# A change to a kernel

A Trainium2 kernel in raw Bass. Each change is traced through the code before it is run; then its result is given, and at the end why.

## The inputs

The reference program's inputs, by name, type and shape:

~~~text
L0_attn_x: float32 [4, 512, 256]
L0_attn_Wqkv: float32 [256, 768]
L0_attn_bqkv: float32 [768]
L0_attn_Wout: float32 [256, 256]
L0_attn_bout: float32 [256]
L0_ffn_gate_w: float32 [8, 256]
L0_ffn_gate_b: float32 [8]
L0_ffn_w1: float32 [8, 512, 256]
L0_ffn_b1: float32 [8, 512]
L0_ffn_w2: float32 [8, 256, 256]
L0_ffn_b2: float32 [8, 256]
L1_attn_Wq: float32 [256, 256]
L1_attn_bq: float32 [256]
L1_attn_Wk: float32 [128, 256]
L1_attn_bk: float32 [128]
L1_attn_Wv: float32 [128, 256]
L1_attn_bv: float32 [128]
L1_attn_Wo: float32 [256, 256]
L1_attn_bo: float32 [256]
L1_attn_rand_matrix: float32 [8, 16]
L1_ffn_W1: float32 [1024, 256]
L1_ffn_W2: float32 [256, 1024]
L1_ffn_W3: float32 [1024, 256]
~~~

## The kernel

This version passes the check below. Parts that the changes do not touch are left out, as marked.

~~~python
from contextlib import ExitStack
import numpy as np
import concourse.bass as bass
from concourse import mybir
ALU = mybir.AluOpType
ACT = mybir.ActivationFunctionType
F32 = mybir.dt.float32
F32R = mybir.dt.float32r
U32 = mybir.dt.uint32
I32 = mybir.dt.int32
AX_X = mybir.AxisListType.X
P = 128
BATCH, SEQ, D = 4, 512, 256
TOKENS = BATCH * SEQ
TILES = TOKENS // P
BATCH_P = P // BATCH
BT = SEQ // P
KC = D // P
EPS = 1e-5
E, I = 8, 256
IC = I // P
HID = 1024
HC = HID // P
H, HD = 16, 16
HALF = HD // 2
HKV = 8
# ... lines 27 to 36 left out
def f32(ap):
    return ap.bitcast(F32)
class Shared:
    pass
# ... lines 41 to 50 left out
class Norm:
# ... lines 52 to 59 left out
        self.turned = s("turned")
        self.hi_done = s("hi_done")
        self.lo_done = s("lo_done")
    def slot(self, b):
        return b % self.slots if isinstance(b, int) else 0
    def stats(self, dve, b, x_block):
        nc, g, q = self.nc, self.g, self.slot(b)
        for i in range(BT):
            last = nc.vector.bn_stats(g.bn6[:, q, i, :], x_block(i))
        last.then_inc(self.stats_done, 1)
        dve.wait_ge(self.stats_done, 1)
        dve.wait_ge(self.stats_done, b + 1)
        for i in range(BT):
            last = nc.vector.bn_aggr(g.bn2[:, q, i, :], g.bn6[:, q, i, :])
        last.then_inc(self.var_done, 1)
    def rstd(self, pool, b):
        nc, g, q = self.nc, self.g, self.slot(b)
        pool.wait_ge(self.var_done, b + 1)
        nc.gpsimd.tensor_tensor(g.var_eps[:, q, :], g.bn2[:, q, :, 1], g.eps[:, 0:BT], ALU.add) \
            .then_inc(self.eps_done, 1)
        pool.wait_ge(self.eps_done, b + 1)
        nc.gpsimd.tensor_tensor(g.rstd[:, q, :], g.var_eps[:, q, :], g.neg_half[:, 0:BT], ALU.pow) \
            .then_inc(self.rstd_done, 1)
    def normalise(self, dve, b, x_block):
        nc, g, q = self.nc, self.g, self.slot(b)
        dve.wait_ge(self.rstd_done, b + 1)
        if not isinstance(b, int) or b >= self.slots:
            dve.wait_ge(self.turned, b - self.slots + 1)
        for i in range(BT):
            last = nc.vector.tensor_scalar(g.xn[:, q, i, :], x_block(i), g.bn2[:, q, i, 0:1],
                                           g.rstd[:, q, i:i + 1], ALU.subtract, ALU.mult)
        last.then_inc(self.xn_done, 1)
    def turn(self, pe, b, banks):
        nc, g, q = self.nc, self.g, self.slot(b)
        pe.wait_ge(self.xn_done, b + 1)
        if not isinstance(b, int) or b >= self.slots:
            pe.wait_ge(self.lo_done, b - self.slots + 1)
        for k in range(KC):
            for i in range(BT):
                last = nc.tensor.transpose(g.ps[:, banks + k, i * P:(i + 1) * P],
                                           g.xn[:, q, i, k * P:(k + 1) * P], g.ident[:, :])
        last.then_inc(self.turned, 1)
    def high(self, act, b, banks, xt_hi):
        act.wait_ge(self.turned, b + 1)
        self.nc.scalar.activation(xt_hi, self.g.ps[:, banks:banks + KC, :], ACT.Copy) \
            .then_inc(self.hi_done, 1)
    def low(self, dve, b, banks, xt_hi, xt_lo):
        dve.wait_ge(self.hi_done, b + 1)
        self.nc.vector.tensor_tensor(xt_lo, self.g.ps[:, banks:banks + KC, :], f32(xt_hi),
                                     ALU.subtract).then_inc(self.lo_done, 1)
def program(nc, ins, out):
    with ExitStack() as ctx:
        sb = lambda n, shape, dt=F32: ctx.enter_context(nc.sbuf_tensor(n, shape, dt))
        sem = lambda n: ctx.enter_context(nc.semaphore(n))
        g = Shared()
        g.ps = ctx.enter_context(nc.psum_tensor("ps", [P, 8, 512], F32))
        g.x = sb("x", [P, TILES, D])
        g.turned_dram = [nc.dram_tensor(f"x_turned{n}", (TOKENS, D), F32, kind="Internal").ap() for n in range(2)]
        g.ident = sb("ident", [P, P])
# ... lines 119 to 123 left out
        g.rstd = sb("rstd", [P, BATCH, BT])
# ... lines 125 to 132 left out
        g.row = sb("row", [P, 1])
# ... lines 134 to 146 left out
        one = KC * HID * 4
        ahead = lambda n, q, shape: nc.alloc_sbuf_tensor_at(f"{n}{q % 2}", shape, F32R, offset=nc.sbuf_top - (q + 1) * one)
        g.w3 = [ahead("w3_", q, [P, KC, HID]) for q in (0, 1)]
        g.w2 = [ahead("w2_", q, [P, HC, D]) for q in (2, 3)]
        experts_stage(nc, g, ins, 1, None)
# ... lines 152 to 160 stand in the diff
    return rows.rearrange("(p a) d -> p a d", a=TILES)
def by_heads(rows, b):
    return rows[b * SEQ:(b + 1) * SEQ, :].rearrange("(h q) d -> q h d", h=TILES)
def x_of(g):
    return lambda b: (lambda i: g.x[:, b * BT + i, :])
class Region:
    def __init__(self, nc, ctx, name, size):
        self.nc, self.name = nc, name
        self.base = self.at = nc.sbuf_base
        self.end = self.base + size
        ctx.enter_context(nc.sbuf_tensor(name, [P, size // 4], F32))
    def __call__(self, name, shape, dt=F32):
        tensor = self.nc.alloc_sbuf_tensor_at(f"{self.name}_{name}", shape, dt, offset=self.at)
        self.at += -(-4 * int(np.prod(shape[1:])) // 32) * 32
        assert self.at <= self.end, (self.name, name, self.at - self.end)
        return tensor
    def again(self):
        self.at = self.base
def constants(nc, pool, g, done):
# ... lines 180 to 189 left out
    nc.gpsimd.iota(g.ahead[:, :], [[1, P]], base=0, channel_multiplier=-1, **exact).then_inc(done, 1)
    pool.wait_ge(done, 1)
    nc.gpsimd.tensor_scalar(g.strict[:, :], g.ahead[:, :], 0.0, None, ALU.is_gt)
    nc.gpsimd.tensor_scalar(g.minus_low[:, :], g.row[:, :], float(LO_ROW), -1.0, ALU.is_ge, ALU.mult).then_inc(done, 1)
    pool.wait_ge(done, 2)
    nc.gpsimd.tensor_scalar(g.row_e[:, :], g.minus_low[:, :], float(LO_ROW), None, ALU.mult).then_inc(done, 1)
    pool.wait_ge(done, 3)
    nc.gpsimd.tensor_tensor(g.row_e[:, :], g.row_e[:, :], g.row[:, :], ALU.add).then_inc(done, 1)
def experts_stage(nc, g, ins, which, x_dram):
    with ExitStack() as ctx:
        tag = f"moe{which}"
        sb = lambda n, shape, dt=F32: ctx.enter_context(nc.sbuf_tensor(f"{tag}_{n}", shape, dt))
        sem = Semaphores(nc, ctx, tag)
# ... lines 203 to 209 left out
        iota = sb("iota", [P, E])
# ... lines 211 to 242 left out
        g.xn = wide("xn", [P, BATCH, BT, D])
# ... lines 244 to 248 left out
        xt = [narrow(f"xt{q}", [P, 2, KC, SEQ], F32R) for q in range(2)]
# ... lines 250 to 267 left out
        pool_const, hi_split, lo_split, zeroed = sem("pool_const"), sem("hi_split"), sem("lo_split"), sem("zeroed")
# ... lines 269 to 284 left out
        norm = Norm(nc, sem, g, "norm", BATCH)
# ... lines 286 to 302 left out
        x_block = x_of(g)
        @block.sync
        def _(sp):
            if which == 0:
                for b in range(BATCH):
                    sp.dma_start(g.x[:, b * BT:(b + 1) * BT, :], x_dram[:, b * BT:(b + 1) * BT, :]) \
                        .then_inc(x_here[b], 16)
                    if b == 0:
                        sp.dma_start(g.ident[:, :], ins["ident"]).then_inc(consts, 16)
            sp.dma_start(gate_w[:, :, :], ins["gate_w"]).then_inc(small_here, 16)
            sp.dma_start(gate_b[:, :], ins["gate_b"].rearrange("(a e) -> a e", a=1).partition_broadcast(P)) \
                .then_inc(small_here, 16)
            sp.dma_start(iota[:, :], ins["iota"]).then_inc(small_here, 16)
            sp.wait_ge(zeroed, 1)
            for r in (0, LO_ROW):
                sp.dma_start(b2_src[r:r + E, :], ins["b2"]).then_inc(b2_here, 16)
            sp.dma_start(b1_all[:, :, :], ins["moe"].rearrange("e p n -> p e n")[:, :, REC_W1 + REC_W2:REC]) \
                .then_inc(b1_here, 16)
            def record(e):
                sp.dma_start(f32(w[1][:, e, :]), ins["moe"][e][:, 0:REC_W1 + REC_W2]).then_inc(rec_here[e], 16)
            for e in range(E // 2):
                record(e)
            for b in range(BATCH):
                sp.wait_ge(norm.xn_done, b + 1)
                sp.dma_start(by_tiles(g.xn_dram[:, :], b), g.xn[:, b, :, :]).then_inc(xn_stored, 16)
# ... lines 328 to 334 left out
            if which == 1:
                sp.dma_start(w3_raw[:, :, :], ins["w3"]).then_inc(w3_here, 16)
# ... lines 337 to 345 left out
        def _(pool):
# ... lines 347 to 349 left out
            nc.gpsimd.memset(b2_src[:, :], 0.0).then_inc(zeroed, 1)
# ... lines 351 to 380 left out
        def _(pe):
# ... lines 382 to 438 left out
            def turn(j):
                pe.wait_ge(gathered[j % 2], 32 * (j // 2 + 1))
                for i in range(2):
                    for k in range(KC):
                        last = nc.tensor.transpose(x_bank(j)[:, (i * KC + k) * P:(i * KC + k + 1) * P],
                                                   xs[:, j % 2, i, k * P:(k + 1) * P], g.ident[:, :])
                last.then_inc(x_turned, 1)
# ... lines 446 to 506 left out
        def _(act):
            def high(e):
                act.wait_ge(rec_here[e], 16)
                nc.scalar.activation(w[0][:, e, :], f32(w[1][:, e, :]), ACT.Copy).then_inc(hi_split, 1)
# ... lines 511 to 584 left out
        def _(dve):
            def low(b):
                norm.low(dve, b, 4 + 2 * (b % 2), xt[0][:, b % 2, :, :], xt[1][:, b % 2, :, :])
            def stats(b):
                if which == 0:
                    dve.wait_ge(x_here[b], 16)
                norm.stats(dve, b, x_block(b))
# ... lines 592 to 793 left out
def attention_stage(nc, g, ins):
    with ExitStack() as ctx:
        sb = lambda n, shape, dt=F32: ctx.enter_context(nc.sbuf_tensor(f"att_{n}", shape, dt))
        sem = Semaphores(nc, ctx, "att")
        xn = sb("xn", [P, BT, D])
        xt = [sb(f"xt{q}", [P, KC, SEQ], F32R) for q in range(2)]
        ct = [sb(f"ct{q}", [P, KC, SEQ], F32R) for q in range(2)]
        b_row = sb("b_row", [P, 3 * D], F32R)
        bout = sb("bout", [P, D])
# ... lines 803 to 822 left out
        consts, zeroed, ready, cleared = sem("consts"), sem("zeroed"), sem("ready"), sem("cleared")
# ... lines 824 to 826 left out
        a_done, b_done, rot_done, hi_done, lo_done = (
# ... lines 828 to 833 left out
        ct_ps, chi_done, clo_done, out_ps, x_biased, x_added = (
            sem("ct_ps"), sem("chi_done"), sem("clo_done"), sem("out_ps"), sem("x_biased"), sem("x_added"))
        x_stored, x_turned = sem("x_stored"), sem("x_turned")
        norm = Norm(nc, sem, g, "norm", BATCH)
# ... lines 838 to 847 left out
        def _(sp):
            row = lambda ap: ap.rearrange("(a n) -> a n", a=1)
# ... lines 850 to 866 left out
        def _(pool):
# ... lines 868 to 892 left out
            def low(n):
                pool.wait_ge(hi_done, n + 1)
                b, i = n // BT, n % BT
                halves = rot[:, n % 2, :].rearrange("p (s h d) -> p s h d", s=2, d=HD)
                for s, (stack, hi, lo) in enumerate(((q_stack, 0, 1), (k_stack, 0, 2))):
                    last = nc.gpsimd.tensor_tensor(stack[:, b % 2, i, :, lo * HD:(lo + 1) * HD], halves[:, s, :, :],
                                                   f32(stack[:, b % 2, i, :, hi * HD:(hi + 1) * HD]), ALU.subtract)
                last.then_inc(lo_done, 1)
            def keep_causal(t):
                w, step = t // STEPS, t % STEPS
                pool.wait_ge(exp_done, 2 * t + 2)
                for j in SHIFTED[step]:
                    block = probs[:, w % 3, :, part(j):part(j) + P]
                    last = nc.gpsimd.affine_select(block, block, [[0, 2], [1, P]], ALU.is_ge, 0.0, base=0,
                                                   channel_multiplier=-1)
# ... lines 908 to 1160 left out
        def _(act):
# ... lines 1162 to 1179 left out
            def high(b, i):
                n = 4 * b + i
                act.wait_ge(rot_done, n + 1)
                if b >= 2:
                    act.wait_ge(q2_ps, PAIR * (b - 1))
                halves = rot[:, n % 2, :].rearrange("p (s h d) -> p s h d", s=2, d=HD)
                cols = lambda stack: stack[:, b % 2, i, :, :].rearrange("p h (c d) -> p h c d", d=HD)
                twice = lambda s: halves[:, s, :, :].unsqueeze(2).to_broadcast([P, H, 2, HD])
                nc.scalar.activation(cols(q_stack)[:, :, 0:3:2, :], twice(0), ACT.Copy)
                nc.scalar.activation(cols(k_stack)[:, :, 0:2, :], twice(1), ACT.Copy).then_inc(hi_done, 1)
# ... lines 1190 to 1278 left out
        def _(dve):
            tiles = lambda b: (lambda i: g.x[:, b * BT + i, :])
            def normalise(b):
                dve.wait_ge(norm.rstd_done, b + 1)
                if b:
                    dve.wait_ge(xt_ps, 2 * b)
                for i in range(BT):
                    last = nc.vector.tensor_scalar(xn[:, i, :], g.x[:, b * BT + i, :], g.bn2[:, b, i, 0:1],
                                                   g.rstd[:, b, i:i + 1], ALU.subtract, ALU.mult)
                last.then_inc(xn_done, 1)
# ... lines 1289 to 1292 left out
            def rope_a(n):
                dve.wait_ge(qk_out, n + 1)
                if n >= 2:
                    dve.wait_ge(lo_done, n - 1)
# ... lines 1297 to 1338 left out
            def add(b, half, bank):
# ... lines 1340 to 1342 left out
                nc.vector.tensor_tensor(rows, rows, g.ps[:, bank, :], ALU.add).then_inc(x_added, 1)
# ... lines 1344 to 1346 left out
            nc.vector.scalar_tensor_tensor(out=b_row[:, :], in0=f32(b_hi[:, :]), scalar=g.minus_low[:, :],
                                           in1=b_src[:, :], op0=ALU.mult, op1=ALU.add).then_inc(b_row_done, 1)
# ... lines 1349 to 1412 left out
                normalise_sums(BATCH - 1, i, i)
            low_context(BATCH - 1, 0, 5)
# ... lines 1415 to 1421 stand in the diff
        sem = Semaphores(nc, ctx, tag)
        g.xn = sb("xn", [P, 2, BT, D])
        xt = [sb(f"xt{q}", [P, 2, KC, SEQ], F32R) for q in range(2)]
        sig = sb("sig", [P, 2, SEQ])
        gated = sb("gated", [P, 2, SEQ])
        y = sb("y", [P, 2, SEQ])
        yhi = sb("yhi", [P, 4, SEQ], F32R)
        ylo = sb("ylo", [P, 4, SEQ], F32R)
# ... lines 1430 to 1438 stand in the diff
        pair = lambda b: 4 + 2 * (b % 2)
        block = ctx.enter_context(nc.Block())
        @block.sync
        def _(sp):
# ... lines 1443 to 1448 stand in the diff
                    sp.wait_ge(x_added, m + 1)
                    tiles = slice(m * BT, (m + 1) * BT)
                    for b in range(BATCH):
                        sp.dma_start(by_heads(rows, b)[:, tiles, :], g.x[b * BATCH_P:(b + 1) * BATCH_P, tiles, :]) \
                            .then_inc(stored, 16)
# ... lines 1454 to 1462 stand in the diff
        @block.tensor
        def _(pe):
            def turn(b):
                if b >= 2:
                    pe.wait_ge(x_added, b - 1)
                norm.turn(pe, b, pair(b))
            def first(n):
# ... lines 1470 to 1472 left out
                if c == 0:
                    pe.wait_ge(norm.lo_done, b + 1)
# ... lines 1475 to 1481 left out
            def second(n):
                b, c = n // HC, n % HC
                pe.wait_ge(ylo_done, n + 1)
                for i in range(BT):
                    o = g.ps[:, pair(b) + i // 2, (i % 2) * D:(i % 2 + 1) * D]
                    at = slice(i * P, (i + 1) * P)
                    for q, (a, w) in enumerate(((yhi, 0), (yhi, 1), (ylo, 0))):
                        last = nc.tensor.matmul(o, a[:, n % 4, at], g.w2[w][:, c, :],
# ... lines 1490 to 1502 stand in the diff
        @block.scalar
        def _(act):
# ... lines 1505 to 1509 left out
            def high(n):
                act.wait_ge(y_done, n + 1)
# ... lines 1512 to 1518 stand in the diff
                if n + 1 < UNITS:
                    sigmoid(n + 1)
                high(n)
                if which == 0 and n == UNITS - HC:
                    act.wait_ge(raw_here, 32)
                    for raw, w in zip(raws, (g.lqkv, g.lout)):
# ... lines 1525 to 1530 stand in the diff
                dve.wait_ge(sig_done, n + 1)
                if n >= 2:
                    dve.wait_ge(y_done, n - 1)
                nc.vector.tensor_tensor(gated[:, n % 2, :], g.ps[:, bank(n, 0), :], sig[:, n % 2, :], ALU.mult) \
# ... lines 1535 to 1541 left out
            def low(n):
                dve.wait_ge(yhi_done, n + 1)
                nc.vector.tensor_tensor(ylo[:, n % 4, :], y[:, n % 2, :], f32(yhi[:, n % 4, :]), ALU.subtract) \
                    .then_inc(ylo_done, 1)
            def add(b):
                dve.wait_ge(second_done, HC * (b + 1))
                for i in range(BT):
                    x = g.x[:, b * BT + i, :]
                    last = nc.vector.scalar_tensor_tensor(
# ... lines 1551 to 1559 stand in the diff
                b, c = n // HC, n % HC
                if n + 1 < UNITS:
                    gate(n + 1)
                low(n)
# ... lines 1564 to 1567 left out
                if c == 1 and b + 1 < BATCH:
                    norm.stats(dve, b + 1, x_block(b + 1))
                if c == 2 and b + 1 < BATCH:
# ... lines 1571 to 1578 stand in the diff
    N2 = QK * ANG
    V0 = 256
    GROUPS = BATCH
    LEAD = 8
    RING = (0, 1, 7)
    TWO_PI = 2.0 * np.pi
    ROUND = 1.5 * 2.0 ** 23
    with ExitStack() as ctx:
        sb = lambda n, shape, dt=F32: ctx.enter_context(nc.sbuf_tensor(f"fea_{n}", shape, dt))
# ... lines 1588 to 1605 stand in the diff
        turns = sb("turns", [P, 2, QKH, HALF])
        whole = sb("whole", [P, 2, QKH, HALF])
        rest = sb("rest", [P, 2, QKH, HALF])
        apart = sb("apart", [P, 3, HKV, H, HALF])
        sums = sb("sums", [P, 2, HKV, H])
# ... lines 1611 to 1620 stand in the diff
        apart_done, sin_done, sin2_done = sem("apart_done"), sem("sin_done"), sem("sin2_done")
# ... lines 1622 to 1628 stand in the diff
        STEPS = range(-LEAD, TILES + 3)
        def front(s):
            n = s + LEAD
            return (n // BT, n % BT) if n // BT < GROUPS else (None, None)
# ... lines 1633 to 1655 stand in the diff
                sp.dma_start(g.x[b * BATCH_P:(b + 1) * BATCH_P, :, :], by_heads(g.turned_dram[1], b)) \
# ... lines 1657 to 1677 stand in the diff
                    pool.wait_ge(turns_done, t - 3)
                nc.gpsimd.tensor_tensor(inv_norm[:, t % 4, :], norm2[:, t % 4, :], g.neg_half[:, 0:QKH], ALU.pow) \
                    .then_inc(inv_done, 1)
            def differences(t):
# ... lines 1682 to 1684 left out
                nc.gpsimd.tensor_tensor(
# ... lines 1686 to 1688 left out
                    ALU.subtract).then_inc(apart_done, 1)
            for s in STEPS:
                gr, a = front(s)
                if is_tile(s + 3):
                    inverse(s + 3)
                if is_tile(s + 2):
# ... lines 1695 to 1705 stand in the diff
                pe.wait_ge(widened, gr + 1)
                if gr:
                    pe.wait_ge(roped, QK * gr)
                for q in range(2):
                    for i in range(BT):
                        last = nc.tensor.transpose(g.ps[:, q, i * P:(i + 1) * P],
                                                   rope_wide[:, q, i, :, :].rearrange("p h d -> p (h d)"), g.ident[:, :])
                last.then_inc(tables_ps, 1)
            def turn(gr):
                pe.wait_ge(tables_done, gr + 1)
                norm.turn(pe, gr, 0)
            def project(gr, c):
                pe.wait_ge(norm.lo_done, gr + 1)
                steps = [(k, a, b) for k in range(KC) for a, b in ((0, 0), (0, 1), (1, 0))]
                for q, (k, a, b) in enumerate(steps):
                    last = nc.tensor.matmul(g.ps[:, RING[c], :], g.lqkv[b][:, k, c * P:(c + 1) * P],
                                            xt[a][:, gr % 2, k, :], start=(q == 0), stop=(q == len(steps) - 1))
                last.then_inc(proj_ps, 1)
            def tile(t):
# ... lines 1725 to 1733 stand in the diff
                out = g.ps[:, bank, V0:V0 + HKV * HD]
                for q, (k, a, b) in enumerate(steps):
                    nc.tensor.matmul(out, xt[a][:, gr % 2, k, at], g.lqkv[b][:, k, QK * P:2 * D],
                                     start=(q == 0), stop=False)
                nc.tensor.matmul(out, one[:, :], v_bias[:, :], start=False, stop=True)
                pe.wait_ge(roped, QK * (gr + 1))
# ... lines 1740 to 1748 left out
            def gather(t):
# ... lines 1750 to 1752 left out
                for k in range(HKV):
                    last = nc.tensor.matmul(g.ps[:, 5 + t % 2, 0:D], g.ident[:, :],
                                            wv_prod[:, t % 2, k, :, :].rearrange("p h d -> p (h d)"),
                                            start=(k == 0), stop=(k == HKV - 1))
                last.then_inc(ctx_ps, 1)
            for s in STEPS:
                gr, a = front(s)
                if is_tile(s + 4):
# ... lines 1761 to 1769 stand in the diff
                    project(gr, 1)
                elif a == 3:
                    project(gr, 2)
            pe.wait_ge(ctx_out, TILES)
            def turn_context(it):
                for k in range(KC):
                    for i in range(BT):
                        row = context[:, it * BT + i, k * (P // HD):(k + 1) * (P // HD), :]
# ... lines 1778 to 1780 left out
            def project_context(it):
                pe.wait_ge(ctx_lo, it + 1)
                if it >= 2:
                    pe.wait_ge(x_added, it - 1)
                for i in range(BT):
# ... lines 1786 to 1792 stand in the diff
            turn_context(1)
            for it in range(BATCH):
# ... lines 1795 to 1804 stand in the diff
                norm.high(act, gr, 0, xt[0][:, gr % 2, :, :])
            def widen(gr):
                if gr:
                    act.wait_ge(tables_ps, gr)
# ... lines 1809 to 1812 left out
                last.then_inc(widened, 1)
            def tables(gr):
                act.wait_ge(tables_ps, gr + 1)
                if gr >= 2:
                    act.wait_ge(roped, QK * (gr - 1))
                nc.scalar.activation(table[:, gr % 2, :, :], g.ps[:, 0:2, :], ACT.Copy).then_inc(tables_done, 1)
            def square(gr, c):
                act.wait_ge(proj_ps, QK * gr + c + 1)
                if gr:
                    act.wait_ge(tile_ps, BT * gr)
                nc.scalar.activation(squares[:, c, :], g.ps[:, RING[c], :], ACT.Square,
                                     bias=bias[:, c:c + 1]).then_inc(squared, 1)
            def values(t):
# ... lines 1826 to 1828 left out
                nc.scalar.activation(v[:, t % 8, :, :].rearrange("p k d -> p (k d)"),
                                     g.ps[:, 2 + t % 3, V0:V0 + HKV * HD], ACT.Copy).then_inc(v_out, 1)
# ... lines 1831 to 1838 left out
            def out_of_psum(t):
                act.wait_ge(ctx_ps, t + 1)
                nc.scalar.activation(context[:, :, t, :],
                                     g.ps[:, 5 + t % 2, 0:D].rearrange("p (h d) -> p h d", d=HD), ACT.Copy,
                                     scale=-2.0 * (H // HKV) / HD).then_inc(ctx_out, 1)
            for s in STEPS:
# ... lines 1845 to 1855 stand in the diff
                    square(gr, 1)
                    square(gr, 2)
# ... lines 1858 to 1862 left out
                    values(s + 4)
            for it in range(BATCH):
# ... lines 1865 to 1872 stand in the diff
                dve.wait_ge(squared, QK * gr + c + 1)
                if gr >= 2:
                    dve.wait_ge(tile_ps, BT * (gr - 1))
                for q, part in enumerate((part_c, part_s)):
# ... lines 1877 to 1886 left out
            def angles(t):
# ... lines 1888 to 1890 left out
                nc.vector.scalar_tensor_tensor(
                    out=turns[:, t % 2, :, :], in0=g.ps[:, 2 + t % 3, 0:N2].rearrange("p (n e) -> p n e", e=HALF),
                    scalar=1.0 / TWO_PI, in1=inv_norm[:, t % 4, :].unsqueeze(2).to_broadcast([P, QKH, HALF]),
                    op0=ALU.mult, op1=ALU.mult).then_inc(turns_done, 1)
            def wholes(t):
# ... lines 1896 to 1898 left out
                nc.vector.tensor_scalar(whole[:, t % 2, :, :], turns[:, t % 2, :, :], ROUND, ROUND,
                                        ALU.add, ALU.subtract).then_inc(whole_done, 1)
            def rests(t):
# ... lines 1902 to 1904 left out
                nc.vector.tensor_tensor(rest[:, t % 2, :, :], turns[:, t % 2, :, :], whole[:, t % 2, :, :],
                                        ALU.subtract).then_inc(rest_done, 1)
# ... lines 1907 to 1912 left out
            def shift(t):
                dve.wait_ge(summed, t + 1)
                flat = sums[:, t % 2, :, :].rearrange("p k h -> p (k h)")
                nc.vector.tensor_scalar(flat, flat, HALF / 2.0, None, ALU.subtract).then_inc(shifted, 1)
            def weigh(t):
# ... lines 1918 to 1920 left out
                nc.vector.tensor_tensor(
                    wv_prod[:, t % 2, :, :, :],
                    sums[:, t % 2, :, :].unsqueeze(3).to_broadcast([P, HKV, H, HD]),
                    v[:, t % 8, :, :].unsqueeze(2).to_broadcast([P, HKV, H, HD]), ALU.mult).then_inc(prod_done, 1)
            for s in STEPS:
# ... lines 1926 to 1931 left out
                    total(s)
                if is_tile(s + 2):
# ... lines 1934 to 1942 stand in the diff
                if is_tile(s + 2):
# ... lines 1944 to 1953 stand in the diff
            def add(it):
                dve.wait_ge(x_biased, it + 1)
                dve.wait_ge(out_ps, it + 1)
                bank = 4 + 2 * (it % 2)
                nc.vector.tensor_tensor(x_block(it), x_block(it),
                                        g.ps[:, bank:bank + 2, :].rearrange("p b (t d) -> p (b t) d", d=D), ALU.add) \
# ... lines 1960 to 1970 stand in the diff
    w1 = a["L0_ffn_w1"].reshape(E, IC, P, 2, KC, P).transpose(0, 5, 4, 1, 3, 2).reshape(E, P, REC_W1)
    w2 = a["L0_ffn_w2"].reshape(E, D, IC, P).transpose(0, 3, 2, 1).reshape(E, P, REC_W2)
# ... lines 1973 to 1999 left out
def kernel(**inputs):
# ... lines 2001 to 2006 left out
    arrays, ins = {}, {}
    for name, a in laid.items():
        arrays[f"in_{name}"] = _np.ascontiguousarray(a)
        ins[name] = nc.dram_tensor(f"in_{name}", a.shape, _mybir.dt.from_np(a.dtype), kind="ExternalInput").ap()
# ... lines 2011 to 2014 left out
~~~

## The check

Each version is built for the chip and then run in the instruction-level simulator with its race detector on. The run must end, and the outputs must be finite and agree with the reference within bounds. A version can fail by a data race, a semaphore race, a deadlock, NaN or inf, wrong values, a read of memory that it has not written, or a refusal by the build. The simulator fills memory that was never written with NaN and refuses most reads of bytes that still belong to an earlier tile. The race detector takes semaphore waits and drains, with what follows from them, as order. Queue order serves between TensorE's matmuls and transposes, except in the row-tile case below; on another engine it does not order a compute instruction's write after an earlier compute instruction's read, whatever the distance. It also counts as data races, when nothing orders them, two engines on one PSUM bank and 32-partition quadrant, reads included; two matmuls from different row tiles of one tiling mode into one bank and quadrant; and two Pool instructions in which different Q7 cores both read or both write the same 16 partitions, the cores being counted from each operand's start partition. A wait on an engine's compute instruction covers its earlier compute instructions. Most reads of SBUF or PSUM bytes last written under another tensor's name are refused, padding included.

## Change 1, to the kernel above

~~~diff
--- before.py
+++ after.py
@@ -152,9 +152,23 @@
         ctx.enter_context(nc.sbuf_tensor("w_space", [P, one], F32, side="right"))
         g.lqkv = upper(ctx, "lqkv", [P, KC, 2 * D])
         g.lout = upper(ctx, "lout", [P, KC, D])
-        hadamard_stage(nc, g, ins, 0, out, None)
-        features_stage(nc, g, ins)
-        hadamard_stage(nc, g, ins, 1, out, sem("stored"))
+        f = Shared()
+        f.bias = sb("bias", [P, 3])
+        f.v_bias = sb("v_bias", [1, HKV * HD])
+        f.one = sb("one", [1, P])
+        f.bout = sb("lbout", [P, D])
+        f.rope = [sb(f"rope{q}", [P, TILES, HD]) for q in range(2)]
+        f.rope_wide = sb("rope_wide", [P, 2, BT, P // HD, HD])
+        f.table = sb("table", [P, 2, 2, SEQ])
+        f.between = sb("between", [P, 2, P // HD])
+        f.head_ones = sb("head_ones", [P, P // HD])
+        f.rand_blocks = sb("rand_blocks", [P, 2, P // HD * HALF])
+        f.norm = Norm(nc, sem, g, "fea_norm", 2)
+        f.next_norm = Norm(nc, sem, g, "had1_norm", 2)
+        f.widened, f.tables_ps, f.tables_done = sem("widened"), sem("tables_ps"), sem("tables_done")
+        hadamard_stage(nc, g, ins, 0, out, None, f)
+        features_stage(nc, g, ins, f)
+        hadamard_stage(nc, g, ins, 1, out, sem("stored"), f)
 def by_tiles(rows, b):
     return rows.rearrange("(t p) d -> p t d", p=P)[:, b * BT:(b + 1) * BT, :]
 def by_sixteens(rows):
@@ -1415,7 +1429,7 @@
             low_context(BATCH - 1, 1, 6)
             add(BATCH - 1, 0, 0)
             add(BATCH - 1, 1, 1)
-def hadamard_stage(nc, g, ins, which, out, stored):
+def hadamard_stage(nc, g, ins, which, out, stored, f):
     with ExitStack() as ctx:
         tag = f"had{which}"
         sb = lambda n, shape, dt=F32: ctx.enter_context(nc.sbuf_tensor(f"{tag}_{n}", shape, dt))
@@ -1430,9 +1444,12 @@
         if which == 0:
             raws = [sb("lqkv_raw", [P, KC, 2 * D]), sb("lout_raw", [P, KC, D])]
         raw_here, raw_hi = sem("raw_here"), sem("raw_hi")
+        rope_here, bias_here, blocks_here = sem("rope_here"), sem("bias_here"), sem("blocks_here")
+        zeroed, ones_done = sem("zeroed"), sem("ones_done")
         both_ps, sig_done, gate_done, y_done = sem("both_ps"), sem("sig_done"), sem("gate_done"), sem("y_done")
         yhi_done, ylo_done, second_done, x_added = sem("yhi_done"), sem("ylo_done"), sem("second_done"), sem("x_added")
-        norm = Norm(nc, sem, g, "norm", 2)
+        norm = Norm(nc, sem, g, "norm", 2) if which == 0 else f.next_norm
+        BLOCKS = P // HD
         UNITS = HC * BATCH
         x_block = x_of(g)
         bank = lambda n, half: 2 * (n % 2) + half
@@ -1443,6 +1460,23 @@
             if which == 0:
                 for raw, name in zip(raws, ("lqkv", "lout")):
                     sp.dma_start(raw[:, :, :], ins[name]).then_inc(raw_here, 16)
+                sp.dma_start(f.rope[0][:, :, :], ins["rope_c16"]).then_inc(rope_here, 16)
+                sp.dma_start(f.rope[1][:, :, :], ins["rope_s16"]).then_inc(rope_here, 16)
+                sp.dma_start(f.bias[:, :], ins["lbias"][0:3 * P].rearrange("(c p) -> p c", p=P),
+                             allow_slow_non_contiguous=True).then_inc(bias_here, 16)
+                sp.dma_start(f.v_bias[:, :], ins["lbias"][3 * P:2 * D].rearrange("(a n) -> a n", a=1)) \
+                    .then_inc(bias_here, 16)
+                sp.dma_start(f.bout[:, :], ins["lbout"].rearrange("(a n) -> a n", a=1).partition_broadcast(P)) \
+                    .then_inc(bias_here, 16)
+                sp.wait_ge(zeroed, 1)
+                for n in range(BLOCKS):
+                    to = slice(n * HALF, (n + 1) * HALF)
+                    sp.dma_start(f.rand_blocks[n * HD:(n + 1) * HD, 0, to], ins["rand"]).then_inc(blocks_here, 16)
+                    sp.dma_start(f.rand_blocks[n * HD:n * HD + HALF, 1, to], ins["rand"][HALF:HD, :]) \
+                        .then_inc(blocks_here, 16)
+                    sp.dma_start(f.rand_blocks[n * HD + HALF:(n + 1) * HD, 1, to], ins["rand"][0:HALF, :]) \
+                        .then_inc(blocks_here, 16)
+                sp.wait_ge(bias_here, 16 * 3)
             if which == 1:
                 rows = out.rearrange("b s d -> (b s) d")
                 for m in range(BATCH):
@@ -1454,9 +1488,27 @@
                 sp.wait_ge(stored, 16 * BATCH * BATCH)
         @block.gpsimd
         def _(pool):
-            for b in range(BATCH):
-                norm.rstd(pool, b)
+            if which == 1:
+                for b in range(1, BATCH):
+                    norm.rstd(pool, b)
             if which == 0:
+                norm.rstd(pool, 0)
+                nc.gpsimd.memset(f.one[:, :], 1.0)
+                nc.gpsimd.memset(f.rand_blocks[:, :, :], 0.0).then_inc(zeroed, 1)
+                nc.gpsimd.iota(f.between[:, 0, :], [[HD, BLOCKS]], base=0, channel_multiplier=-1,
+                               allow_small_or_imprecise_dtypes=True).then_inc(ones_done, 1)
+                pool.wait_ge(ones_done, 1)
+                nc.gpsimd.tensor_scalar(f.between[:, 1, :], f.between[:, 0, :], 0.0, None, ALU.is_le)
+                nc.gpsimd.tensor_scalar(f.head_ones[:, :], f.between[:, 0, :], -float(HD), None, ALU.is_gt) \
+                    .then_inc(ones_done, 1)
+                pool.wait_ge(ones_done, 2)
+                nc.gpsimd.tensor_tensor(f.head_ones[:, :], f.head_ones[:, :], f.between[:, 1, :], ALU.mult)
+                norm.rstd(pool, 1)
+                pool.wait_ge(blocks_here, 16 * 3 * BLOCKS)
+                nc.gpsimd.tensor_scalar(f.rand_blocks[:, 1, :], f.rand_blocks[:, 1, :], -1.0, None, ALU.mult)
+                norm.rstd(pool, 2)
+                norm.rstd(pool, 3)
+                f.norm.rstd(pool, 0)
                 for n, (raw, w) in enumerate(zip(raws, (g.lqkv, g.lout))):
                     pool.wait_ge(raw_hi, n + 1)
                     nc.gpsimd.tensor_tensor(w[1][:, :, :], raw[:, :, :], f32(w[0][:, :, :]), ALU.subtract)
@@ -1490,13 +1542,29 @@
                                                 start=(c == 0 and q == 0 and i % 2 == 0),
                                                 stop=(c == HC - 1 and q == 2), skip_group_check=True)
                 last.then_inc(second_done, 1)
-            turn(0)
+            def turn_ahead():
+                pe.wait_ge(x_added, BATCH - 1)
+                f.norm.turn(pe, 0, pair(BATCH))
+            def turn_tables():
+                pe.wait_ge(f.widened, 1)
+                pe.wait_ge(f.norm.lo_done, 1)
+                for q in range(2):
+                    for i in range(BT):
+                        last = nc.tensor.transpose(g.ps[:, pair(BATCH) + q, i * P:(i + 1) * P],
+                                                   f.rope_wide[:, q, i, :, :].rearrange("p h d -> p (h d)"), g.ident[:, :])
+                last.then_inc(f.tables_ps, 1)
+            if which == 0:
+                turn(0)
             first(0)
             first(1)
             for n in range(UNITS):
                 b, c = n // HC, n % HC
                 if c == 3 and b + 1 < BATCH:
                     turn(b + 1)
+                elif c == 3 and which == 0:
+                    turn_ahead()
+                elif c == 5 and b + 1 == BATCH and which == 0:
+                    turn_tables()
                 if n + 2 < UNITS:
                     first(n + 2)
                 second(n)
@@ -1512,7 +1580,8 @@
                 if n >= 4:
                     act.wait_ge(second_done, n - 3)
                 nc.scalar.activation(yhi[:, n % 4, :], y[:, n % 2, :], ACT.Copy).then_inc(yhi_done, 1)
-            norm.high(act, 0, pair(0), xt[0][:, 0, :, :])
+            if which == 0:
+                norm.high(act, 0, pair(0), xt[0][:, 0, :, :])
             sigmoid(0)
             for n in range(UNITS):
                 b, c = n // HC, n % HC
@@ -1525,6 +1594,19 @@
                         nc.scalar.activation(w[0][:, :, :], raw[:, :, :], ACT.Copy).then_inc(raw_hi, 1)
                 if c == 3 and b + 1 < BATCH:
                     norm.high(act, b + 1, pair(b + 1), xt[0][:, (b + 1) % 2, :, :])
+                elif c == 3 and which == 0:
+                    f.norm.high(act, 0, pair(BATCH), xt[0][:, 0, :, :])
+                elif c == 4 and b + 1 == BATCH and which == 0:
+                    act.wait_ge(rope_here, 32)
+                    for q in range(2):
+                        last = nc.scalar.activation(
+                            f.rope_wide[:, q, :, :, :],
+                            f.rope[q][:, 0:BT, :].unsqueeze(2).to_broadcast([P, BT, BLOCKS, HD]), ACT.Copy)
+                    last.then_inc(f.widened, 1)
+                elif c == 6 and b + 1 == BATCH and which == 0:
+                    act.wait_ge(f.tables_ps, 1)
+                    nc.scalar.activation(f.table[:, 0, :, :], g.ps[:, pair(BATCH):pair(BATCH) + 2, :], ACT.Copy) \
+                        .then_inc(f.tables_done, 1)
         @block.vector
         def _(dve):
             def gate(n):
@@ -1551,9 +1633,10 @@
                         out=x, in0=g.ps[:, pair(b) + i // 2, (i % 2) * D:(i % 2 + 1) * D], scalar=0.5, in1=x,
                         op0=ALU.mult, op1=ALU.add)
                 last.then_inc(x_added, 1)
-            norm.stats(dve, 0, x_block(0))
-            norm.normalise(dve, 0, x_block(0))
-            norm.low(dve, 0, pair(0), xt[0][:, 0, :, :], xt[1][:, 0, :, :])
+            if which == 0:
+                norm.stats(dve, 0, x_block(0))
+                norm.normalise(dve, 0, x_block(0))
+                norm.low(dve, 0, pair(0), xt[0][:, 0, :, :], xt[1][:, 0, :, :])
             gate(0)
             product(0)
             for n in range(UNITS):
@@ -1571,8 +1654,17 @@
                     norm.normalise(dve, b + 1, x_block(b + 1))
                 if c == 4 and b + 1 < BATCH:
                     norm.low(dve, b + 1, pair(b + 1), xt[0][:, (b + 1) % 2, :, :], xt[1][:, (b + 1) % 2, :, :])
+                if which == 0 and b + 1 == BATCH:
+                    if c == 1:
+                        dve.wait_ge(x_added, 1)
+                        f.norm.stats(dve, 0, x_block(0))
+                    elif c == 2:
+                        dve.wait_ge(norm.turned, BATCH - 1)
+                        f.norm.normalise(dve, 0, x_block(0))
+                    elif c == 4:
+                        f.norm.low(dve, 0, pair(BATCH), xt[0][:, 0, :, :], xt[1][:, 0, :, :])
             add(BATCH - 1)
-def features_stage(nc, g, ins):
+def features_stage(nc, g, ins, f):
     QK = 3
     QKH = H + HKV
     ANG = P // HD * HALF
@@ -1588,18 +1680,13 @@
         sem = Semaphores(nc, ctx, "fea")
         g.xn = sb("xn", [P, 2, BT, D])
         xt = [sb(f"xt{q}", [P, 2, KC, SEQ], F32R) for q in range(2)]
-        bias = sb("bias", [P, QK])
-        v_bias = sb("v_bias", [1, HKV * HD])
-        one = sb("one", [1, P])
-        bout = sb("bout", [P, D])
-        rope = [sb(f"rope{q}", [P, TILES, HD]) for q in range(2)]
-        rope_wide = sb("rope_wide", [P, 2, BT, P // HD, HD])
-        table = sb("table", [P, 2, 2, SEQ])
-        between = sb("between", [P, 2, P // HD])
-        head_ones = sb("head_ones", [P, P // HD])
-        rand_blocks = sb("rand_blocks", [P, 2, ANG])
-        part_c = sb("part_c", [P, 2, QK, SEQ])
-        part_s = sb("part_s", [P, 2, QK, SEQ])
+        bias, v_bias, one, bout = f.bias, f.v_bias, f.one, f.bout
+        rope, rope_wide, table, head_ones, rand_blocks = f.rope, f.rope_wide, f.table, f.head_ones, f.rand_blocks
+        parts = Region(nc, ctx, "fea_parts", 24576)
+        part_c = parts("part_c", [P, 2, QK, SEQ])
+        part_s = parts("part_s", [P, 2, QK, SEQ])
+        parts.again()
+        ct = [parts(f"ct{q}", [P, 2, KC, SEQ], F32R) for q in range(2)]
         squares = sb("squares", [P, QK, SEQ])
         norm2 = sb("norm2", [P, 4, QKH])
         inv_norm = sb("inv_norm", [P, 4, QKH])
@@ -1611,10 +1698,7 @@
         v = sb("v", [P, 8, HKV, HD])
         wv_prod = sb("wv_prod", [P, 2, HKV, H, HD])
         context = sb("context", [P, H, TILES, HD])
-        blocks_here, bout_here = sem("blocks_here"), sem("bout_here")
-        bias_here, rope_here, zeroed = sem("bias_here"), sem("rope_here"), sem("zeroed")
-        ones_done, negated = sem("ones_done"), sem("negated")
-        widened, tables_ps, tables_done = sem("widened"), sem("tables_ps"), sem("tables_done")
+        widened, tables_ps, tables_done = f.widened, f.tables_ps, f.tables_done
         proj_ps, roped, squared = sem("proj_ps"), sem("roped"), sem("squared")
         tile_ps, clamped, inv_done, v_out = sem("tile_ps"), sem("clamped"), sem("inv_done"), sem("v_out")
         turns_done, whole_done, rest_done = sem("turns_done"), sem("whole_done"), sem("rest_done")
@@ -1622,7 +1706,7 @@
         summed, shifted, prod_done, ctx_ps, ctx_out = sem("summed"), sem("shifted"), sem("prod_done"), sem("ctx_ps"), sem("ctx_out")
         x_stored, x_turned, x_biased, x_added = sem("x_stored"), sem("x_turned"), sem("x_biased"), sem("x_added")
         ctx_turned, ctx_hi, ctx_lo, out_ps = sem("ctx_turned"), sem("ctx_hi"), sem("ctx_lo"), sem("out_ps")
-        norm = Norm(nc, sem, g, "norm", 2)
+        norm, next_norm = f.norm, f.next_norm
         x_tile = lambda it: (lambda i: g.x[:, it * BT + i, :])
         x_block = lambda it: g.x[:, it * BT:(it + 1) * BT, :]
         is_tile = lambda t: 0 <= t < TILES
@@ -1633,23 +1717,7 @@
         block = ctx.enter_context(nc.Block())
         @block.sync
         def _(sp):
-            sp.dma_start(rope[0][:, :, :], ins["rope_c16"]).then_inc(rope_here, 16)
-            sp.dma_start(rope[1][:, :, :], ins["rope_s16"]).then_inc(rope_here, 16)
-            sp.dma_start(bias[:, :], ins["lbias"][0:QK * P].rearrange("(c p) -> p c", p=P),
-                         allow_slow_non_contiguous=True).then_inc(bias_here, 16)
-            sp.dma_start(v_bias[:, :], ins["lbias"][QK * P:2 * D].rearrange("(a n) -> a n", a=1)) \
-                .then_inc(blocks_here, 16)
-            sp.wait_ge(zeroed, 1)
-            for n in range(P // HD):
-                to = slice(n * HALF, (n + 1) * HALF)
-                sp.dma_start(rand_blocks[n * HD:(n + 1) * HD, 0, to], ins["rand"]).then_inc(blocks_here, 16)
-                sp.dma_start(rand_blocks[n * HD:n * HD + HALF, 1, to], ins["rand"][HALF:HD, :]) \
-                    .then_inc(blocks_here, 16)
-                sp.dma_start(rand_blocks[n * HD + HALF:(n + 1) * HD, 1, to], ins["rand"][0:HALF, :]) \
-                    .then_inc(blocks_here, 16)
             sp.dma_start(by_sixteens(g.turned_dram[1]), g.x[:, :, :]).then_inc(x_stored, 16)
-            row = ins["lbout"].rearrange("(a n) -> a n", a=1).partition_broadcast(P)
-            sp.dma_start(bout[:, :], row).then_inc(bout_here, 16)
             sp.wait_ge(norm.xn_done, GROUPS)
             sp.wait_ge(x_stored, 16)
             for b in range(BATCH):
@@ -1657,21 +1725,6 @@
                     .then_inc(x_turned, 16)
         @block.gpsimd
         def _(pool):
-            nc.gpsimd.memset(one[:, :], 1.0)
-            nc.gpsimd.memset(rand_blocks[:, :, :], 0.0).then_inc(zeroed, 1)
-            nc.gpsimd.iota(between[:, 0, :], [[HD, P // HD]], base=0, channel_multiplier=-1,
-                           allow_small_or_imprecise_dtypes=True).then_inc(ones_done, 1)
-            pool.wait_ge(ones_done, 1)
-            nc.gpsimd.tensor_scalar(between[:, 1, :], between[:, 0, :], 0.0, None, ALU.is_le)
-            nc.gpsimd.tensor_scalar(head_ones[:, :], between[:, 0, :], -float(HD), None, ALU.is_gt) \
-                .then_inc(ones_done, 1)
-            pool.wait_ge(ones_done, 2)
-            nc.gpsimd.tensor_tensor(head_ones[:, :], head_ones[:, :], between[:, 1, :], ALU.mult) \
-                .then_inc(ones_done, 1)
-            norm.rstd(pool, 0)
-            pool.wait_ge(blocks_here, 16 * (1 + 3 * (P // HD)))
-            nc.gpsimd.tensor_scalar(rand_blocks[:, 1, :], rand_blocks[:, 1, :], -1.0, None, ALU.mult) \
-                .then_inc(negated, 1)
             def inverse(t):
                 pool.wait_ge(clamped, t + 1)
                 if t >= 4:
@@ -1695,11 +1748,11 @@
                     differences(s + 2)
                 if a == 0 and gr:
                     norm.rstd(pool, gr)
-            pool.wait_ge(bout_here, 16)
             pool.wait_ge(x_turned, 16 * BATCH)
             for it in range(BATCH):
                 nc.gpsimd.tensor_tensor(x_block(it), x_block(it), bout[:, :].unsqueeze(1).to_broadcast([P, BT, D]),
                                         ALU.add).then_inc(x_biased, 1)
+            next_norm.rstd(pool, 0)
         @block.tensor
         def _(pe):
             def turn_tables(gr):
@@ -1725,9 +1778,6 @@
                 gr, i = t // BT, t % BT
                 at = slice(i * P, (i + 1) * P)
                 bank = 2 + t % 3
-                if t == 0:
-                    pe.wait_ge(ones_done, 3)
-                    pe.wait_ge(negated, 1)
                 if t >= 3:
                     pe.wait_ge(turns_done, t - 2)
                 steps = [(k, a, b) for k in range(KC) for a, b in ((0, 0), (0, 1), (1, 0))]
@@ -1761,9 +1811,9 @@
                     tile(s + 4)
                 if is_tile(s - 1):
                     gather(s - 1)
-                if a == 0:
+                if a == 0 and gr:
                     turn_tables(gr)
-                elif a == 1:
+                elif a == 1 and gr:
                     turn(gr)
                 elif a == 2:
                     project(gr, 0)
@@ -1786,7 +1836,7 @@
                     steps = [(k, a, b) for k in range(KC) for a, b in ((0, 0), (0, 1), (1, 0))]
                     for q, (k, a, b) in enumerate(steps):
                         last = nc.tensor.matmul(g.ps[:, 4 + 2 * (it % 2) + i // 2, (i % 2) * D:(i % 2 + 1) * D],
-                                                xt[a][:, it % 2, k, i * P:(i + 1) * P], g.lout[b][:, k, :],
+                                                ct[a][:, it % 2, k, i * P:(i + 1) * P], g.lout[b][:, k, :],
                                                 start=(q == 0), stop=(q == len(steps) - 1))
                 last.then_inc(out_ps, 1)
             turn_context(0)
@@ -1795,10 +1845,9 @@
                 project_context(it)
                 if it + 2 < BATCH:
                     turn_context(it + 2)
+            next_norm.turn(pe, 0, 0)
         @block.scalar
         def _(act):
-            act.wait_ge(rope_here, 32)
-            act.wait_ge(bias_here, 16)
             def high(gr):
                 if gr >= 2:
                     act.wait_ge(tile_ps, BT * (gr - 1))
@@ -1845,11 +1894,11 @@
                 gr, a = front(s)
                 if is_tile(s + 1):
                     half_sines(s + 1)
-                if a == 0:
+                if a == 0 and gr:
                     widen(gr)
-                elif a == 1:
+                elif a == 1 and gr:
                     tables(gr)
-                elif a == 2:
+                elif a == 2 and gr:
                     high(gr)
                 elif a == 3:
                     square(gr, 0)
@@ -1865,8 +1914,9 @@
                 act.wait_ge(ctx_turned, it + 1)
                 if it >= 2:
                     act.wait_ge(out_ps, it - 1)
-                nc.scalar.activation(xt[0][:, it % 2, :, :], g.ps[:, 2 * (it % 2):2 * (it % 2) + KC, :], ACT.Copy) \
+                nc.scalar.activation(ct[0][:, it % 2, :, :], g.ps[:, 2 * (it % 2):2 * (it % 2) + KC, :], ACT.Copy) \
                     .then_inc(ctx_hi, 1)
+            next_norm.high(act, 0, 0, xt[0][:, 0, :, :])
         @block.vector
         def _(dve):
             def rotate(gr, c):
@@ -1934,9 +1984,9 @@
                     wholes(s + 2)
                 if is_tile(s):
                     shift(s)
-                if a == 1:
+                if a == 1 and gr:
                     norm.normalise(dve, gr, x_tile(gr))
-                elif a == 2:
+                elif a == 2 and gr:
                     norm.low(dve, gr, 0, xt[0][:, gr % 2, :, :], xt[1][:, gr % 2, :, :])
                 elif a == 3:
                     rotate(gr, 0)
@@ -1944,10 +1994,8 @@
                     rests(s + 2)
                 if is_tile(s):
                     weigh(s)
-                if a == 0:
+                if a == 0 and gr:
                     norm.stats(dve, gr, x_tile(gr))
-                    if gr == 0:
-                        dve.wait_ge(bias_here, 16)
                 elif a == 3:
                     rotate(gr, 1)
                     rotate(gr, 2)
@@ -1960,11 +2008,17 @@
                     .then_inc(x_added, 1)
             for it in range(BATCH):
                 dve.wait_ge(ctx_hi, it + 1)
-                nc.vector.tensor_tensor(xt[1][:, it % 2, :, :], g.ps[:, 2 * (it % 2):2 * (it % 2) + KC, :],
-                                        f32(xt[0][:, it % 2, :, :]), ALU.subtract).then_inc(ctx_lo, 1)
+                nc.vector.tensor_tensor(ct[1][:, it % 2, :, :], g.ps[:, 2 * (it % 2):2 * (it % 2) + KC, :],
+                                        f32(ct[0][:, it % 2, :, :]), ALU.subtract).then_inc(ctx_lo, 1)
                 if it:
                     add(it - 1)
+                if it == 2:
+                    dve.wait_ge(x_added, 1)
+                    next_norm.stats(dve, 0, x_tile(0))
+            dve.wait_ge(norm.turned, GROUPS)
+            next_norm.normalise(dve, 0, x_tile(0))
             add(BATCH - 1)
+            next_norm.low(dve, 0, 0, xt[0][:, 0, :, :], xt[1][:, 0, :, :])
 def _laid_out(a):
     c = np.ascontiguousarray
     chunked = lambda w: c(w.reshape(-1, P, w.shape[-1]).transpose(1, 0, 2))
~~~

### Trace

1. Hunks, in order.
- program: `f` holds bias, v_bias, one, lbout, rope, rope_wide, table, between, head_ones, rand_blocks, two `Norm`s and three semaphores. All three stages receive it.
- hadamard semaphores: rope_here, bias_here, blocks_here, zeroed, ones_done. `norm` is local for which 0 and `f.next_norm` for which 1.
- hadamard sync and pool: constant loads, the rand_blocks build, `f.norm.rstd(pool, 0)`.
- hadamard PE: `turn_ahead`, `turn_tables` into banks `pair(BATCH)` = 4, 5.
- hadamard ACT: `f.norm.high` into had0's `xt[0][:, 0]`, then rope_wide and table.
- hadamard DVE: `f.norm` stats, normalise, low into had0's xn and `xt[1][:, 0]`.
- features: constants taken from `f`; part_c, part_s and new `ct` in a Region of 24576 bytes; group 0's stats, rstd, normalise, turn, high, low and tables removed; `next_norm` block 0 done at the end, into features' `xt`.

2. Space. hadamard 0's own listed tensors are about 58 KiB, g.x 16 KiB, the weights about 60 KiB. The total is far from 208 KiB. In the Region, part_c is 2·3·512·4 = 12288, and two make 24576. After `again()`, the two `ct` take 2·8192 = 16384. Both assertions hold.

3. Constants in had0. Pool's memset of rand_blocks increments zeroed, and SP waits 1 before its 24 DMAs. Pool waits `16 * 3 * BLOCKS` = 384 before negating. `one` is a memset and v_bias, bias and bout are covered by `sp.wait_ge(bias_here, 16 * 3)`. head_ones' two sources come before the instruction whose increment brings ones_done to 2, and Pool waits for 2. Rope loads raise rope_here to 32, which ACT awaits. The removed waits on negated, ones_done 3, bout_here and bias_here thus refer to work finished in an earlier stage's block. Nothing printed contradicts order between the blocks.

4. Does f.norm block 0 race on bn6, bn2 and rstd slot 0 in had0? The last user is norm b = 2. `normalise(2)` waits rstd_done 3, behind the aggregate and both Pool instructions. normalise(2)'s reads end in xn_done 3, then PE turned 3, ACT hi_done 3, and DVE waits hi_done 3 in low(2). The f.norm stats come at b = 3, c = 1, after that on DVE, and `rstd` on Pool waits for f.norm.var_done. Ordered.

5. xn slot 0: turn(2) was its last reader among transposes. `dve.wait_ge(norm.turned, BATCH - 1)` asks for 3, which turn(2) supplies. Closed. xt slot 0: `first` for units 16 to 23 read it; at n = 27 PE issues turn_ahead after those, and its turned increment covers earlier PE work. `high` waits f.norm.turned 1. Closed.

6. Banks: block 2 accumulated in `pair(2)` = 4 and add(2) reads it. `pe.wait_ge(x_added, BATCH - 1)` asks for 3, add(2)'s count. Block 3 uses banks 6 and 7. turn_tables overwrites 4 and 5 after `f.norm.lo_done` 1, which comes after high and low have read. The table copy waits tables_ps 1. The exact place of add(2) in the DVE loop is in lines left out; the passing turn(b + 1) at c = 3 waits for the corresponding add, and turn_ahead is one block later in the same pattern. No cycle appears: high at c = 3 and widen at c = 4 precede tables at c = 6, and PE reaches turn_tables at c = 5.

7. Now the hand-over to features. `f.norm.high(act, 0, pair(BATCH), xt[0][:, 0, :, :])` writes the hadamard `xt`, whose allocation is `xt = [sb(f"xt{q}", [P, 2, KC, SEQ], F32R) ...]` with `sb` naming `f"{tag}_{n}"`: had0_xt0 and had0_xt1. The stage's ExitStack then ends and these tensors are freed. features_stage has its own `xt = [sb(f"xt{q}", ...)]` under `f"fea_{n}"`: fea_xt0 and fea_xt1. Both stages allocate g.xn and then xt first, so the addresses may well coincide.

8. Who writes fea_xt0 slot 0 before its first read? At group 0, the ACT branch is now `elif a == 2 and gr: high(gr)`, which 0 makes false. DVE's low has the same `and gr`. The next write of slot 0 is group 2. PE still runs `elif a == 2: project(gr, 0)` for gr = 0. It passes `pe.wait_ge(norm.lo_done, gr + 1)` at once, because had0 raised lo_done to 1.

9. project(0, 0) reads `xt[a][:, gr % 2, k, :]` = fea_xt0 and fea_xt1, slot 0. Those bytes were last written as had0_xt0 and had0_xt1. Could the same address make this legal? The check says most reads of bytes last written under another tensor's name are refused. If the bases differ instead, the read finds other tensors' bytes or unwritten ones. Either case fails as a read of memory not written by this tensor. By contrast the weights lqkv and w3 are carried through one handle on `g`, and table and rope_wide through one handle on `f`; xt is not.

10. The same fault returns later: `next_norm.high(act, 0, 0, xt[0][:, 0, :, :])` writes fea_xt0, while had1's first(0) would take its activations from had1_xt after `norm.lo_done` 1, with no write of block 0 under that name.

11. The remaining places. ct[0] overwrites part_c bytes after ctx_turned, which follows the PE tiles reading part_c; reads of ct follow writes as ct. next_norm.turn into banks 0, 1 follows project_context(3); its wait on ctx_lo 3 for it = 2 covers the last readers of those banks. `dve.wait_ge(norm.turned, GROUPS)` asks for 4: one in had0 plus three here. `sp.wait_ge(norm.xn_done, GROUPS)` likewise reaches 4. None of these hangs.

12. Weighing. had0 traces clean in the printed lines. The first fault met is certain on every schedule: the first projection of group 0 in features reads fea_xt bytes last written under had0_xt's name. The simulator is expected to refuse that read before any output exists; the had1 repeat comes later.

Verdict before the run: it reads memory that it has not written, or goes out of bounds (chance of passing: 5 in 100).

### Result

The version read memory that it had not written, or went out of bounds.

~~~text
RuntimeError: Attempt to read data for sbuf tensor fea_xt0 (id: 203) accessed memory that's potentially conflicting with
  - had0_xt0 (line 1435, 
~~~

## Trying a fix

Step 9 found it: the message's `fea_xt0` (id 203) is the tensor read, `had0_xt0` (line 1435) the conflicting one; the text is cut there. Group 0's halves need one handle across stages, as do step 10's for hadamard 1. Restoring per-stage work would undo the change.

~~~diff
--- before.py
+++ after.py
@@ -164,4 +164,5 @@
         f.head_ones = sb("head_ones", [P, P // HD])
         f.rand_blocks = sb("rand_blocks", [P, 2, P // HD * HALF])
+        f.xt = [sb(f"shared_xt{q}", [P, 2, KC, SEQ], F32R) for q in range(2)]
         f.norm = Norm(nc, sem, g, "fea_norm", 2)
         f.next_norm = Norm(nc, sem, g, "had1_norm", 2)
@@ -1436,5 +1437,5 @@
         sem = Semaphores(nc, ctx, tag)
         g.xn = sb("xn", [P, 2, BT, D])
-        xt = [sb(f"xt{q}", [P, 2, KC, SEQ], F32R) for q in range(2)]
+        xt = f.xt
         sig = sb("sig", [P, 2, SEQ])
         gated = sb("gated", [P, 2, SEQ])
@@ -1680,5 +1681,5 @@
         sem = Semaphores(nc, ctx, "fea")
         g.xn = sb("xn", [P, 2, BT, D])
-        xt = [sb(f"xt{q}", [P, 2, KC, SEQ], F32R) for q in range(2)]
+        xt = f.xt
         bias, v_bias, one, bout = f.bias, f.v_bias, f.one, f.bout
         rope, rope_wide, table, head_ones, rand_blocks = f.rope, f.rope_wide, f.table, f.head_ones, f.rand_blocks
~~~

Both hand-overs now write and read slot 0 of one pair of tensors, so `project(0, 0)` and hadamard 1's `first(0)` find bytes of their own name. Each stage loses the 16 KiB that the program gains, so the totals stay. The slot parity agrees in all stages. The remaining risk is a race or wait that the refused read hid, in the new end of the features stage or in left-out lines; the printed waits there appear sufficient. Chance of passing: 82 in 100.

The patched version passed the check.

The pass bears out the shared handle at both hand-overs, though no run tested either alone, and the patched version was not run on a chip. It removes the dependence on address reuse, adds no wait and gives up no part of the change. Where the stages' addresses already coincided, both versions move the same values through the same kind of slots, so there the patch only quiets the check. `g.xn` can stay per stage, since each printed `turn` follows a `normalise` in its own stage. The pair could as well be allocated once on `g`.

## Why change 1 failed

The rule comes from the check: most reads of bytes last written under another tensor's name are refused, even where the address is the same. Before the change, group 0's high and low ran inside features and block 0's inside hadamard 1, so each stage wrote its own xt before its matmuls read it.

On a chip (not run) the stale bytes are likely the right ones: both stages allocate xn and then xt, of equal shapes, first after the same base. The checker alone then objects; the allocator's code is not printed.

The trace in hindsight. The verdict and the fix's forecast were right. Steps 7 to 9 decided it.

Step 3 is false in "head_ones' two sources come before the instruction whose increment brings ones_done to 2": between[:, 1] does, but head_ones is written by that very instruction. The wait for 2 still covers both.

Step 10's second fault, the next_norm hand-over to had1's xt, is absent from the patched version, which shares `f.xt`; the failing run stopped earlier, so that fault was never seen in a run. The pass also closes the doubts in steps 3 to 6 and 11 under the simulator. Step 3's order between blocks, step 6's place of add(2), step 10's matmul operands and step 11's part_c readers rested on code that is not printed.

To carry over. When work for one stage is moved into an earlier stage, check for each tensor that carries its result whether both stages hold the same handle; a same-shaped tensor allocated afresh in the later stage has no writer of the moved part under its own name.
